# A change to a kernel

A Trainium2 kernel in Tile. Each change is traced through the code before it is run; then its result is given, and at the end why.

## The inputs

From the reference program:

~~~python
kernel_name = 'mk_gnn_resnorm_d4_gnn_r16_839b92'
~~~

The reference program's inputs, by name, type and shape:

~~~text
x: float32 [6250, 256]
src: int32 [106250]
dst: int32 [106250]
edge_weight: float32 [106250]
L0_gnn_w_self: float32 [256, 256]
L0_gnn_w_neigh: float32 [256, 256]
L1_gnn_W1: float32 [3, 256, 256]
L1_gnn_b1: float32 [3, 256]
L1_gnn_W2: float32 [3, 256, 256]
L1_gnn_b2: float32 [3, 256]
L1_gnn_eps: float32 [3]
L1_gnn_gamma: float32 [3, 256]
L1_gnn_beta: float32 [3, 256]
L2_gnn_W_gc: float32 [256, 256]
L2_gnn_b_gc: float32 [256]
L2_gnn_W_res: float32 [256, 256]
L2_gnn_b_res: float32 [256]
L2_gnn_Wg: float32 [256, 64]
L2_gnn_bg: float32 [64]
L2_gnn_w1: float32 [64, 256, 512]
L2_gnn_b1: float32 [64, 512]
L2_gnn_w2: float32 [64, 512, 256]
L2_gnn_b2: float32 [64, 256]
L2_gnn_gamma: float32 [256]
L2_gnn_beta: float32 [256]
L3_gnn_weight: float32 [256, 256]
L3_gnn_learnable_diag: float32 [256]
L3_gnn_bias: float32 [256]
~~~

## The kernel

This version passes the check below. Parts that the changes do not touch are left out, as marked.

~~~python
from contextlib import ExitStack
import concourse.bass as bass
import concourse.tile as tile
from concourse import mybir
from concourse._compat import with_exitstack
F32 = mybir.dt.float32
F16 = mybir.dt.float16
BF = mybir.dt.bfloat16
U8 = mybir.dt.uint8
I32 = mybir.dt.int32
U32 = mybir.dt.uint32
AF = mybir.ActivationFunctionType
OP = mybir.AluOpType
PSUM = bass.MemoryType.PSUM
DRAM = bass.MemoryType.DRAM
N = 6250
NT = 49
NP = NT * 128
LAST = N - (NT - 1) * 128
E = 106250
EP = 125
EC = E // EP
CT = 19
W = CT * 128
NET = (E + 127) // 128
D = 256
H = 512
NX = 64
CAP = 1024
WPK = 2 * H + 4 * D + 4 + D
ND = 26
DENSE = [b for b in range(NT) if (b + 1) * ND // NT > b * ND // NT]
SPARSE = [b for b in range(NT) if b not in DENSE]
NG = (NT + 5) // 6
HW = NG * 64
RUN = 80
WS = W + RUN
TBL = NT * WS
RR = NT + 2
SORT_STEPS = 9
SORT_RATE = (8, 8, 11, 11)
NB_ALL = 161
NB_SURE = 116
NB_STEP = 9
EPS = 1e-5
LO = 2048.0
SLOTS = NX * CAP
DUMP = SLOTS
DUMPB = SLOTS + 2 * NP
class Banks:
    def __init__(self, pool, same=None, **bufs):
        self.pool, self.same, self.bufs = pool, same or {}, bufs
    def tile(self, shape, dt, name):
        name = self.same.get(name, name)
        return self.pool.tile(shape, dt, name=name, bufs=self.bufs.get(name, 1))
@with_exitstack
def tile_gnn(ctx: ExitStack, tc: tile.TileContext, x, xT, src, dst, ew,
# ... lines 58 to 62 left out
    def dram(name, shape, dt):
        if name in dbg:
            return dbg[name]
        pool = ctx.enter_context(tc.tile_pool(name="d_" + name, bufs=1, space=DRAM))
        return pool.tile(shape, dt, name=name)
# ... lines 68 to 72 left out
    XG = dram("XG", [NP, D], F32)
    LG = dram("LG", [NP, NX], F32)
    X3 = dram("X3", [NP, D], F32)
    DG = dram("DG", [NP, 2], F32)
    TS = [dram(f"TS{i}", [NP, 2 * D], F16) for i in range(4)]
    ADJ = dram("ADJ", [ND, 128, NT * 128], F16)
    AGG = dram("AGG", [NP + 128, D], F32)
    REC = dram("REC", [DUMPB + 128, 2], I32)
    YT = dram("YT", [2 * NP + 128, D], F32)
    META = dram("META", [2, 128, 2], I32)
    SRT = dram("SRT", [2 * TBL + 2 * RR * RUN, 1], F32)
    SP = [mybir.EngineType.SP]
    cp = ctx.enter_context(tc.tile_pool(name="consts", bufs=1))
    gps = ctx.enter_context(tc.tile_pool(name="gps", bufs=1, space=PSUM))
    sop = ctx.enter_context(tc.tile_pool(name="sop", bufs=2))
    def bcast(pool, src_ap, n, name, eng=None):
        t = pool.tile([128, n], F32, name=name)
        (eng or nc.sync).dma_start(t, bass.AP(tensor=src_ap.tensor, offset=src_ap.offset, ap=[[0, 128], [1, n]]))
        return t
    def wload(pool, src_ap, n, name):
        t = pool.tile([128, 2, n], F32, name=name)
        nc.scalar.dma_start(t, src_ap.rearrange("(k p) n -> p k n", p=128))
        return t
    iofi = cp.tile([128, 128], I32, name="iofi")
    nc.gpsimd.iota(iofi, pattern=[[1, 128]], base=0, channel_multiplier=0)
    iopi = cp.tile([128, 2], I32, name="iopi")
    nc.gpsimd.iota(iopi, pattern=[[128, 2]], base=0, channel_multiplier=1)
    iof = cp.tile([128, 128], F32, name="iof")
    nc.vector.tensor_copy(iof, iofi)
    iof16 = cp.tile([128, 128], F16, name="iof16")
    nc.gpsimd.iota(iof16, pattern=[[1, 128]], base=0, channel_multiplier=0, allow_small_or_imprecise_dtypes=True)
    iop = cp.tile([128, 2], F32, name="iop")
    nc.vector.tensor_copy(iop, iopi)
    ones = cp.tile([128, 128], F32, name="ones")
    nc.vector.memset(ones, 1.0)
    ones16 = cp.tile([128, 128], F16, name="ones16")
    nc.vector.memset(ones16, 1.0)
    ident = cp.tile([128, 128], F32, name="ident")
    nc.vector.tensor_scalar(ident, iof, iop[:, 0:1], None, op0=OP.is_equal)
    below16 = cp.tile([128, 128], F16, name="below16")
    nc.vector.tensor_scalar(below16, iof, iop[:, 0:1], None, op0=OP.is_gt)
    epsc = cp.tile([128, 1], F32, name="epsc")
    nc.vector.memset(epsc, EPS)
    rowm = cp.tile([128, 1], F32, name="rowm")
    nc.vector.tensor_scalar(rowm, iop[:, 0:1], float(LAST), None, op0=OP.is_lt)
    onesl = cp.tile([128, 128], F32, name="onesl")
    nc.vector.tensor_scalar(onesl, ones, rowm, None, op0=OP.mult)
    edges = cp.tile([128, NT, CT], I32, name="edges")
    dloc = cp.tile([128, NT, CT], F32, name="dloc")
    prow_i = cp.tile([1, 64], I32, name="prow_i")
    bad_i = cp.tile([1, 1], I32, name="bad_i")
    flags = cp.tile([128, 6], F32, name="flags")
    nc.vector.memset(flags, 0.0)
    rs = cp.tile([128, NT, 2], F32, name="rs")
    rsl = cp.tile([128, NT], F32, name="rsl")
    vals = cp.tile([128, NT, 2], F32, name="vals")
    acc = [cp.tile([128, NX], F16, name=f"acc{i}") for i in range(2)]
    bad2_i = cp.tile([1, 1], I32, name="bad2_i")
    over = cp.tile([128, NT], F32, name="over")
    wgt = cp.tile([128, NT, CT], F32, name="wgt")
    slo = cp.tile([128, NT, CT], F32, name="slo")
    hix = cp.tile([128, NT, CT], F16, name="hix")
    zero16 = cp.tile([128, 2 * NT], F16, name="zero16")
    nc.vector.memset(zero16, 0.0)
    recv = cp.tile([128, 2, 2], I32, name="recv")
    nc.gpsimd.iota(recv, pattern=[[NP, 2], [0, 2]], base=0, channel_multiplier=1)
    nc.gpsimd.iota(recv[:, :, 0], pattern=[[0, 2]], base=0, channel_multiplier=1)
    P = {}
    s_x = ExitStack()
    xa = s_x.enter_context(tc.tile_pool(name="xa", bufs=1))
    P["xs"] = [[xa.tile([128, 2 * D], F16, name=f"xa{a}") for a in range(NT)], None]
    with tc.tile_pool(name="prep", bufs=1) as pp, tc.tile_pool(name="prep_ps", bufs=1, space=PSUM) as pps:
        di = pp.tile([EP, EC + 1], I32, name="di")
        nc.sync.dma_start(di, bass.AP(tensor=dst.tensor, offset=dst.offset, ap=[[EC, EP], [1, EC + 1]]))
        df = pp.tile([EP, EC + 1], F32, name="df")
        nc.vector.tensor_copy(df, di)
        tile0 = pp.tile([128, 64], F32, name="tile0")
        nc.vector.tensor_scalar(tile0, iof[:, :64], 128.0, None, op0=OP.mult)
        has = pp.tile([EP, 64], F32, name="has")
        nc.vector.tensor_scalar(has, tile0[:EP], df[:, 0:1], None, op0=OP.is_gt)
        nxt = pp.tile([EP, 64], F32, name="nxt")
        nc.vector.tensor_scalar(nxt, tile0[:EP], df[:, EC:EC + 1], None, op0=OP.is_gt)
        nc.vector.tensor_tensor(has, has, nxt, OP.subtract)
        cnt = pp.tile([64, 4], F32, name="cnt")
        nc.vector.memset(cnt, 0.0)
        t128 = pp.tile([64, 1], F32, name="t128")
        nc.vector.tensor_scalar(t128, iop[:64, 0:1], 128.0, None, op0=OP.mult)
        for h in range(2):
            a, z = h * 512, min(EC, h * 512 + 512)
            sel = pps.tile([64, 512], F32, name="sel", bufs=2)
            nc.tensor.matmul(sel[:, :z - a], has, df[:, a:z], start=True, stop=True)
            jn = pp.tile([64, 512], F32, name="jn")
            nc.vector.tensor_scalar(jn[:, :z - a], sel[:, :z - a], t128, None, op0=OP.is_lt, op1=OP.add,
                                    accum_out=cnt[:, h:h + 1])
        wh = pp.tile([EP, 2], F32, name="wh")
        nc.vector.tensor_scalar(wh[:, 0:1], iop[:EP, 0:1], float(EC), None, op0=OP.mult)
        nc.vector.memset(wh[:, 1:2], 1.0)
        whp = pps.tile([64, 2], F32, name="whp")
# ... lines 171 to 175 left out
        prp = pps.tile([1, 64], F32, name="prp")
        nc.tensor.transpose(prp, cnt[:, 2:3], ident[:64, :64])
        prow = pp.tile([1, 64], F32, name="prow")
        nc.vector.tensor_copy(prow, prp)
        nc.vector.tensor_copy(prow_i, prow)
        def tile_edges(b):
            v = nc.values_load(prow_i[0:1, b:b + 1], engines=SP, min_val=0, max_val=E,
                               skip_runtime_bounds_check_because="a count of edges")
            dl = cp.tile([128, CT], I32, name="dl", bufs=4)
            for t, a in ((edges[:, b, :], src), (dl, dst), (wgt[:, b, :], ew)):
                nc.sync.dma_start(t, a[bass.ds(v, W)].rearrange("(p c) -> p c", c=CT))
            nc.vector.tensor_scalar(dloc[:, b, :], dl, float(128 * b), None, op0=OP.subtract)
        def tile_sources(pool, b):
            hi = pool.tile([128, 7, CT], I32, name="hi", bufs=2)
            nc.vector.tensor_scalar(hi, edges[:, b:b + 7, :], 7, None, op0=OP.arith_shift_right)
            nc.vector.scalar_tensor_tensor(slo[:, b:b + 7, :], hi, -128.0, edges[:, b:b + 7, :], op0=OP.mult, op1=OP.add)
            no = pool.tile([128, 7, CT], F32, name="no", bufs=2)
            nc.vector.tensor_scalar(no, dloc[:, b:b + 7, :], 127.5, 1000.0, op0=OP.is_gt, op1=OP.mult)
            nc.vector.tensor_tensor(hix[:, b:b + 7, :], hi, no, OP.add)
        for b in range(NT):
            tile_edges(b)
        junk = pp.tile([EP, EC], F32, name="junk")
        nc.vector.tensor_tensor(junk, df[:, :EC], df[:, 1:], OP.is_gt)
        nc.vector.reduce_sum(flags[:EP, 0:1], junk, mybir.AxisListType.X)
        wide = pp.tile([1, NT], F32, name="wide")
        nc.vector.memset(prow[:, NT:NT + 1], float(E))
        nc.vector.tensor_tensor(wide, prow[:, 1:NT + 1], prow[:, :NT], OP.subtract)
        nc.vector.tensor_scalar(wide, wide, float(W), None, op0=OP.is_gt)
        nc.vector.reduce_sum(flags[0:1, 1:2], wide, mybir.AxisListType.X)
        for b in range(0, NT, 7):
            tile_sources(pp, b)
    def init_tables(pool):
        rp = pool.tile([128, SLOTS // 128, 2], I32, name="rp", bufs=1)
        nc.gpsimd.memset(rp, 0)
        nc.gpsimd.iota(rp[:, :, 1], pattern=[[0, SLOTS // 16384], [1, 128]], base=2 * NP, channel_multiplier=0)
        nc.sync.dma_start(REC[0:SLOTS, :].rearrange("(p j) w -> p j w", p=128), rp)
        rq = pool.tile([128, 2], I32, name="rq")
        nc.gpsimd.memset(rq, 0)
        nc.gpsimd.iota(rq[:, 1:2], pattern=[[0, 1]], base=2 * NP, channel_multiplier=1)
        nc.sync.dma_start(REC[DUMPB:, :], rq)
        nc.vector.memset(acc[0], 0.0)
    def init_sort(pool):
        n = (2 * TBL + 127) // 128
        z = pool.tile([128, n], F32, name="sz", bufs=1)
        nc.vector.memset(z, 0.0)
        nc.sync.dma_start(SRT[:128 * n, :].rearrange("(p j) w -> p (j w)", p=128), z)
    def init_y(pool):
        zt = pool.tile([128, 2 * D], F32, name="zt", bufs=1)
        nc.vector.memset(zt, 0.0)
        for k in range(NT):
            nc.sync.dma_start(YT[256 * k:256 * (k + 1), :].rearrange("(p a) d -> p (a d)", p=128), zt)
        nc.sync.dma_start(YT[2 * NP:, :], zt[:, :D])
    def one_hot(pool, v, w, name, bufs, dt=F16, io=None):
        n = v.shape[1]
        t = pool.tile([128, n, w], dt, name=name, bufs=bufs)
        nc.vector.tensor_tensor(t, (iof16 if io is None else io)[:, None, :w].to_broadcast([128, n, w]),
                                v[:, :, None].to_broadcast([128, n, w]), OP.is_equal)
        return t
    def init_runs():
        m = sop.tile([128, 2 * RR], F32, name="ru_m", bufs=1)
        f = sop.tile([128, 2 * RR], F32, name="ru_f", bufs=1)
# ... lines 237 to 241 left out
        P["pass"] = sop.tile([128, 2 * RR], F32, name="ru_p", bufs=1)
        nc.vector.tensor_scalar(P["pass"], f, iop[:, 0:1], None, op0=OP.is_equal)
        ex = sop.tile([128, 1], F32, name="ru_e", bufs=1)
        nc.vector.tensor_scalar(ex, iop[:, 0:1], NT - 0.5, None, op0=OP.is_gt)
        nc.vector.tensor_scalar(m, f, 0.0, ex, op0=OP.is_equal, op1=OP.mult)
        nc.vector.tensor_tensor(P["pass"], P["pass"], m, OP.add)
        P["main"] = sop.tile([128, 1], F32, name="ru_k", bufs=1)
        nc.vector.tensor_scalar(P["main"], ex, -1.0, 1.0, op0=OP.mult, op1=OP.add)
        half = sop.tile([128, 1], F32, name="ru_h", bufs=1)
        nc.vector.tensor_scalar(half, iop[:, 0:1], RR - 0.5, None, op0=OP.is_gt)
        row = sop.tile([128, 1], F32, name="ru_r", bufs=1)
        nc.vector.scalar_tensor_tensor(row, half, float(-RR), iop[:, 0:1], op0=OP.mult, op1=OP.add)
        P["step"] = sop.tile([128, 2], F32, name="ru_c", bufs=1)
# ... lines 255 to 259 left out
        P["dump"] = sop.tile([128, 1], F32, name="ru_d", bufs=1)
        nc.vector.tensor_scalar(P["dump"], iop[:, 0:1], float(RUN), float(2 * TBL), op0=OP.mult, op1=OP.add)
        at = sop.tile([128, 2], F32, name="at", bufs=2)
# ... lines 263 to 268 left out
        P["left"] = sop.tile([128, CT, CT], F16, name="ru_l", bufs=1)
        nc.vector.tensor_tensor(P["left"], iof16[:, :CT, None].to_broadcast([128, CT, CT]),
                                iof16[:, None, :CT].to_broadcast([128, CT, CT]), OP.is_gt)
    def sort_stream():
        S = {}
        def ranks1(b):
            S["ha"] = one_hot(sop, hix[:, b, :], NT, "ha", 1)
        def ranks2(b):
            S["pre"] = gps.tile([128, NT], F32, name="pre")
            for c in range(CT):
                nc.tensor.matmul(S["pre"], below16, S["ha"][:, c, :], start=(c == 0), stop=(c == CT - 1))
        def ranks3(b):
            h = hix[:, b, :]
            eq = sop.tile([128, CT, CT], F16, name="eq", bufs=1)
# ... lines 283 to 285 left out
            own = sop.tile([128, CT], F32, name="own", bufs=1)
            nc.vector.reduce_sum(own, eq, mybir.AxisListType.X)
            jk = sop.tile([128, CT, NT], F16, name="sj", bufs=1)
            nc.vector.tensor_tensor(jk, S["ha"], S["pre"][:, None, :].to_broadcast([128, CT, NT]), OP.mult)
            rk = sop.tile([128, CT], F32, name="rk", bufs=1)
            nc.vector.reduce_sum(rk, jk, mybir.AxisListType.X)
            nc.vector.tensor_tensor(rk, rk, own, OP.add)
            S["rk"] = rk
        def places(b):
            rk = S["rk"]
            t = sop.tile([128, 6, CT], F32, name="pl", bufs=1)
# ... lines 297 to 308 left out
            nc.vector.scalar_tensor_tensor(neg, rk, 3 * RUN - 0.5, neg, op0=OP.is_gt, op1=OP.add)
            nc.vector.reduce_sum(over[:, b:b + 1], neg, mybir.AxisListType.X)
            v1 = sop.tile([128, CT], F32, name="v1", bufs=1)
            nc.vector.scalar_tensor_tensor(v1, dloc[:, b, :], 128.0, slo[:, b, :], op0=OP.mult, op1=OP.add)
            nc.vector.tensor_scalar(v1, v1, float(16384 * b + 1), None, op0=OP.add)
            S["sp"], S["jp"], S["v1"] = sp, jp, v1
        def hots(b, a, z):
            o = one_hot(sop, S["sp"][:, a:z], RR, "so", 1)
            sv = sop.tile([128, z - a, 2, RR], F32, name="sv", bufs=1)
            for k, v in enumerate((S["v1"], wgt[:, b, :])):
                nc.vector.tensor_tensor(sv[:, :, k, :], o, v[:, a:z, None].to_broadcast([128, z - a, RR]), OP.mult)
            S["sv"] = sv
            S["jm"] = one_hot(sop, S["jp"][:, a:z], RUN, "jm", 1, F32, iof)
        def runs(b, a, z):
            if a == 0:
                S["run"] = gps.tile([2 * RR, RUN], F32, name="pre")
            for c in range(a, z):
                nc.tensor.matmul(S["run"], S["sv"][:, c - a].rearrange("p k r -> p (k r)"), S["jm"][:, c - a, :],
                                 start=(c == 0), stop=(c == CT - 1))
        def hots1(b):
            hots(b, 0, 10)
        def runs1(b):
            runs(b, 0, 10)
        def hots2(b):
            hots(b, 10, CT)
        def runs2(b):
            runs(b, 10, CT)
        def out1(b):
            at = P["at"]
            run = sop.tile([2 * RR, RUN], F32, name="run", bufs=3)
            nc.scalar.activation(run, S["run"], AF.Copy)
            cnt = sop.tile([RR, 2], F32, name="cnt", bufs=2)
            jk = sop.tile([RR, RUN], F32, name="cj", bufs=1)
            nc.vector.tensor_scalar(jk, run[:RR], 0.0, None, op0=OP.is_gt, op1=OP.add, accum_out=cnt[:, 1:2])
            u = sop.tile([RR, 2], F32, name="u", bufs=2)
            nc.vector.tensor_scalar(u, at[:RR], P["main"][:RR], None, op0=OP.mult)
            nc.vector.tensor_tensor(u[:, 0:1], u[:, 0:1], cnt[:, 1:2], OP.add)
            ok = sop.tile([128, 2], F32, name="ok2", bufs=2)
            n = 2 * RR
            nc.vector.tensor_tensor(ok[:n, 0:1], at[:n, 0:1], at[:n, 1:2], OP.is_le)
            nc.vector.tensor_tensor(ok[:n, 1:2], at[:n, 0:1], P["dump"][:n], OP.subtract)
            nc.vector.tensor_tensor(ok[:n, 1:2], ok[:n, 1:2], ok[:n, 0:1], OP.mult)
            nc.vector.tensor_tensor(ok[:n, 1:2], ok[:n, 1:2], P["dump"][:n], OP.add)
            ix = sop.tile([128, 1], I32, name="rix", bufs=3)
# ... lines 353 to 356 left out
        def out2(b):
            n = 2 * RR
            st = gps.tile([n, 2], F32, name="pre")
            nc.tensor.matmul(st, P["pass"][:RR, :n], S["u"], start=True, stop=True)
            at = sop.tile([128, 2], F32, name="at", bufs=2)
            nc.vector.tensor_tensor(at[:n], st, P["step"][:n], OP.add)
            P["at"] = at
        for b in range(NT):
            for f in (ranks1, ranks2, ranks3, places, hots1, runs1, hots2, runs2, out1, out2):
                f(b)
                if f is not out1:
                    yield
        fl = sop.tile([128, 1], F32, name="fl", bufs=1)
        nc.vector.reduce_sum(fl, over, mybir.AxisListType.X)
        fp = gps.tile([1, 1], F32, name="pre")
        nc.tensor.matmul(fp, ones[:, 0:1], fl, start=True, stop=True)
        bb = sop.tile([1, 2], F32, name="bb", bufs=1)
# ... lines 374 to 377 left out
    def scales(deg):
        for k in range(2):
            nc.vector.tensor_scalar(rs[:, :, k], deg[:, k, :], 1.0, None, op0=OP.max)
        nc.scalar.activation(rs, rs, AF.Sqrt)
        nc.vector.reciprocal(rs, rs)
        nc.vector.tensor_scalar(rsl, rs[:, :, 1], 1.0 / LO, None, op0=OP.mult)
        nc.sync.dma_start(DG.rearrange("(a p) w -> p a w", p=128), rs)
    def degree_stream(ps):
        hist = ps.tile([128, 2, NT], F32, name="hist")
        P["hist"] = hist
        nc.tensor.matmul(hist.rearrange("p k a -> p (k a)"), ones16, zero16, start=True, stop=False, skip_group_check=True)
        for b in range(NT):
            a = one_hot(sop, hix[:, b, :], NT, "hh", 1)
            for k in range(2 if b in DENSE else 1):
                for c0, c1 in ((0, 10), (10, CT)):
                    r = one_hot(sop, (slo, dloc)[k][:, b, c0:c1], 128, "hr", 1)
                    yield
                    for c in range(c0, c1):
                        to, w = ((hist[:, 0, :], a[:, c, :]), (hist[:, 1, b:b + 1], ones16[:, 0:1]))[k]
                        nc.tensor.matmul(to, r[:, c - c0, :], w, start=False, stop=False, skip_group_check=True)
                    yield
        deg = sop.tile([128, 2, NT], F32, name="deg", bufs=1)
        nc.vector.tensor_copy(deg, hist)
        scales(deg)
        tot = ps.tile([128, NT], F32, name="g1")
        nc.tensor.matmul(tot, ones, deg[:, 0, :], start=True, stop=True)
        ov = sop.tile([128, NT], F32, name="ov", bufs=1)
        nc.vector.tensor_scalar(ov, tot, float(W), None, op0=OP.is_gt)
        nc.vector.reduce_sum(flags[:, 2:3], ov, mybir.AxisListType.X)
        fp = ps.tile([1, 6], F32, name="g1")
        nc.tensor.matmul(fp, ones[:, 0:1], flags, start=True, stop=True)
        fs = sop.tile([1, 8], F32, name="fs", bufs=1)
        nc.vector.tensor_scalar(fs[:, :6], fp, 0.0, None, op0=OP.not_equal)
        nc.vector.reduce_sum(fs[:, 6:7], fs[:, :6], mybir.AxisListType.X)
        nc.vector.tensor_scalar(fs[:, 7:8], fs[:, 6:7], 1.0, None, op0=OP.min)
        nc.vector.tensor_copy(bad_i, fs[:, 7:8])
        yield
    def transposed(wk, ps, rows, name):
        pt = ps.tile([128, 2, 128], F32, name="pt")
        for k in range(2):
            nc.tensor.transpose(pt[:, k, :], rows[:, k * 128:(k + 1) * 128], ident)
        t = wk.tile([128, 2, 128], F32, name=name)
        nc.scalar.activation(t, pt, AF.Copy)
        return t
    def product(ps, pairs, n=D, name="g2"):
        p = ps.tile([128, n], F32, name=name)
        m = [(a, w, k) for a, w in pairs for k in range(2)]
        for i, (a, w, k) in enumerate(m):
            nc.tensor.matmul(p, a[:, k, :], w[:, k, :], start=(i == 0), stop=(i == len(m) - 1))
        return p
    def stats(wk, t):
        st = wk.tile([128, 6], F32, name="st")
        nc.vector.bn_stats(st, t)
        mv = wk.tile([128, 2], F32, name="mv")
        nc.vector.bn_aggr(mv, st)
        r = wk.tile([128, 1], F32, name="r")
        nc.scalar.activation(r, mv[:, 1:2], AF.Sqrt, bias=epsc)
        nc.vector.reciprocal(r, r)
        return mv[:, 0:1], r
    def normed(wk, t, name):
        m, r = stats(wk, t)
        o = wk.tile([128, D], F32, name=name)
        nc.vector.tensor_scalar(o, t, m, r, op0=OP.subtract, op1=OP.mult)
        return o
    def rows(t, o):
        return t[o:o + 128, :] if isinstance(o, int) else t[bass.ds(o, 128), :]
    def load(wk, t, o, name, n=D):
        a = wk.tile([128, n], F32, name=name)
        nc.sync.dma_start(a, rows(t, o))
        return a
    def split(wk, v, b, par, table, scale=1.0):
        x = P["xs"][par][b]
        nc.scalar.activation(x[:, :D], v, AF.Copy)
        vs = wk.tile([128, D], F32, name="vs")
        nc.scalar.activation(vs, v, AF.Copy, scale=LO)
        nc.vector.scalar_tensor_tensor(x[:, D:], x[:, :D], -LO, vs, op0=OP.mult, op1=OP.add)
        nc.scalar.dma_start(rows(table, 128 * b), x)
    def pre0(wk, o):
        xr = load(wk, x, o, "xr")
        xt = wk.tile([128, 2, 128], F32, name="xt")
        cols = xT[:, o:o + 128] if isinstance(o, int) else xT[:, bass.ds(o, 128)]
        nc.sync.dma_start(xt, cols.rearrange("(k p) n -> p k n", p=128))
        return xr, xt
    def stage0(wk, ps, o, agg, pre):
        xr, xt = pre
        a = wk.tile([128, D], F32, name="a")
# ... lines 464 to 468 left out
        sq = wk.tile([128, D], F32, name="vs")
        ss = wk.tile([128, 1], F32, name="ss")
# ... lines 471 to 474 left out
        y = wk.tile([128, D], F32, name="y")
        nc.vector.scalar_tensor_tensor(y, p, ss, xr, op0=OP.mult, op1=OP.add)
# ... lines 477 to 480 left out
    def low(wk, agg, scale):
        t = wk.tile([128, D], F32, name="tl")
        nc.scalar.activation(t, agg[:, D:], AF.Copy, scale=scale)
        return t
    def pre1(tin, l):
        def f(wk, o):
            h = load(wk, tin, o, "h")
            hb = wk.tile([128, D], F32, name="hb")
            nc.vector.tensor_tensor(hb, h, P["b2", l], OP.add)
            x1 = load(wk, X1, o, "xr") if l == 2 else None
            return h, hb, x1
        return f
    def stage1(l, tout):
        def f(wk, ps, o, agg, pre):
            h, hb, x1 = pre
            z = wk.tile([128, D], F32, name="a")
# ... lines 497 to 505 left out
            p1 = ps.tile([128, 2, 128], F32, name="g1")
# ... lines 507 to 510 left out
            m1 = wk.tile([128, 2, 128], F32, name="m1")
# ... lines 512 to 515 left out
            t = wk.tile([128, D], F32, name="y")
            nc.vector.tensor_tensor(t, p2, hb, OP.add)
            m, r = stats(wk, t)
            u = wk.tile([128, D], F32, name="tl")
            nc.vector.scalar_tensor_tensor(u, t, m, P["ga", l], op0=OP.subtract, op1=OP.mult)
            nc.vector.scalar_tensor_tensor(u, u, r, P["be", l], op0=OP.mult, op1=OP.add)
            hn = wk.tile([128, D], F32, name="x1")
# ... lines 523 to 531 left out
            x2s = wk.tile([128, D], F32, name="tl")
# ... lines 533 to 540 left out
    def pre2(wk, o):
        return load(wk, X2, o, "h")
    def stage2(wk, ps, o, agg, x2):
        m = wk.tile([128, D], F32, name="a")
# ... lines 545 to 555 left out
        xg = wk.tile([128, D], F32, name="y")
# ... lines 557 to 562 left out
        lg = wk.tile([128, NX], F32, name="lg", bufs=6 if isinstance(o, int) else 1)
# ... lines 564 to 571 left out
    def route(wk, ps, b, lg):
        mx = wk.tile([128, 8], F32, name="mx")
        nc.vector.max(mx, lg)
        ix = wk.tile([128, 8], U32, name="ix")
        nc.vector.max_index(ix, mx, lg)
        nc.vector.tensor_copy(vals[:, b, :], mx[:, 0:2])
        ef = wk.tile([128, 2], F32, name="ef")
        nc.vector.tensor_copy(ef, ix[:, 0:2])
        oh = wk.tile([128, NX], F16, name="oh")
# ... lines 581 to 584 left out
        pre = ps.tile([128, NX], F32, name="g1")
        nc.tensor.matmul(pre, below16, oh, start=True, stop=False)
        nc.tensor.matmul(pre, ones16, acc[b % 2], start=False, stop=True)
        rk = wk.tile([128, 2], F32, name="rk")
        jk = wk.tile([128, NX], F32, name="jk")
# ... lines 590 to 593 left out
        ok = wk.tile([128, 2], F32, name="ok")
# ... lines 595 to 597 left out
        dump = wk.tile([128, 2], F32, name="dump")
        for k in range(2):
            nc.vector.tensor_scalar(dump[:, k:k + 1], iop[:, 0:1], float(DUMP + k * NP + 128 * b), None, op0=OP.add)
        sl = wk.tile([128, 2], F32, name="sl")
# ... lines 602 to 605 left out
        si = wk.tile([128, 2], I32, name="si", bufs=4)
        nc.vector.tensor_copy(si, sl)
        rc = wk.tile([128, 2, 2], I32, name="rc", bufs=4)
# ... lines 609 to 616 left out
    def pre3(wk, o):
        x3 = load(wk, X3, o, "h")
        xb = wk.tile([128, D], F32, name="hb")
        nc.vector.tensor_tensor(xb, x3, P["b3"], OP.add)
        return x3, xb
    def stage3(wk, ps, o, agg, pre):
        x3, xb = pre
        e = wk.tile([128, D], F32, name="a")
# ... lines 625 to 630 left out
        y = wk.tile([128, D], F32, name="y")
# ... lines 632 to 635 left out
    def hop():
        for g in list(live):
            if next(g, live) is live:
                live.remove(g)
    def finish():
        while live:
            hop()
    def gathers(wk, gp, ps, table, wgt, tiles, pre, stage, degrees=False):
        f16 = table.dtype == F16
        n = 2 * D if f16 else D
        for b in tiles:
            pr = pre(wk, 128 * b)
            agg = ps.tile([128, n], F32, name="agg")
            for c in range(CT):
                g = gp.tile([128, n], table.dtype, name="g")
                nc.gpsimd.indirect_dma_start(
                    out=g, out_offset=None, in_=table,
                    in_offset=bass.IndirectOffsetOnAxis(ap=edges[:, b, c:c + 1], axis=0))
                s = gp.tile([128, 128], table.dtype, name="s", bufs=6)
                io = iof16[:, :128] if f16 else iof
                if wgt is not None:
                    nc.vector.tensor_scalar(s, io, dloc[:, b, c:c + 1], wgt[:, b, c:c + 1],
                                            op0=OP.is_equal, op1=OP.mult)
                else:
                    nc.vector.tensor_scalar(s, io, dloc[:, b, c:c + 1], None, op0=OP.is_equal)
                nc.tensor.matmul(agg, s, g, start=(c == 0), stop=(c == CT - 1))
                if degrees:
                    nc.tensor.matmul(P["hist"][:, 1, b:b + 1], s, ones16[:, 0:1], start=False, stop=False,
                                     skip_group_check=True)
                if c == CT - 1:
                    live.append(stage(wk, ps, 128 * b, agg, pr))
                yield
    def products(wk, ap, ps, par, pre, stage):
        for j, b in enumerate(DENSE):
            pr = pre(wk, 128 * b)
            agg = ps.tile([128, 2 * D], F32, name="agg")
            for a in range(NT):
                if a % 7 == 0:
                    m = ap.tile([128, 7, 128], F16, name="m")
                    nc.sync.dma_start(m.rearrange("p a d -> p (a d)"), ADJ[j, :, a * 128:(a + 7) * 128])
                nc.tensor.matmul(agg, m[:, a % 7, :], P["xs"][par][a], start=(a == 0), stop=(a == NT - 1))
                if a == NT - 1:
                    live.append(stage(wk, ps, 128 * b, agg, pr))
                yield
    def counts(bp, ps):
        iow = bp.tile([128, 2 * HW], F16, name="iow", bufs=1)
        nc.gpsimd.iota(iow, pattern=[[1, 2 * HW]], base=-HW, channel_multiplier=0, allow_small_or_imprecise_dtypes=True)
        nd = len(DENSE)
        got = bp.tile([128, 2, 5 * nd], F32, name="got", bufs=1)
        nc.vector.memset(got, 0.0)
        big = bp.tile([128, nd, 3], F32, name="bbig", bufs=1)
        for j, b in enumerate(DENSE):
            hi = bp.tile([128, CT], I32, name="bhi")
            nc.vector.tensor_scalar(hi, edges[:, b, :], 7, None, op0=OP.arith_shift_right)
            gi = bp.tile([128, CT], I32, name="bgi")
            nc.vector.tensor_scalar(gi, hi, 43.0, None, op0=OP.mult)
            nc.vector.tensor_scalar(gi, gi, 8, None, op0=OP.arith_shift_right)
            dg = bp.tile([128, CT], F32, name="bdg")
            nc.vector.scalar_tensor_tensor(dg, gi, -6.0, hi, op0=OP.mult, op1=OP.add)
            va = bp.tile([128, CT], F32, name="bva")
            nc.vector.memset(va, 1.0)
            t = bp.tile([128, CT], F32, name="bt")
# ... lines 698 to 700 left out
            ky = bp.tile([128, CT], F32, name="bky")
# ... lines 702 to 707 left out
            ps_q = [ps.tile([128, 4, 128], F32, name="bq", bufs=4) for q in range(3)]
            for c in range(CT):
                r = bp.tile([128, 128], BF, name="br", bufs=4)
                nc.vector.tensor_scalar(r, iof16[:, :128], slo[:, b, c:c + 1], va[:, c:c + 1], op0=OP.is_equal, op1=OP.mult)
                v = bp.tile([128, 2 * HW], BF, name="bv", bufs=4)
                nc.vector.tensor_scalar(v, iow, ky[:, c:c + 1], None, op0=OP.is_equal)
                for q in range(3):
                    ng = min(4, NG - 4 * q)
                    nc.tensor.matmul(ps_q[q][:, :ng, :], r, v[:, 512 * q:512 * q + 128 * ng],
                                     start=(c == 0), stop=(c == CT - 1))
                yield
            m = bp.tile([128, NT, 128], F16, name="bm", bufs=1)
            mv = m[:, :NT - 1, :].rearrange("p (g t e) d -> p g t e d", t=3, e=2)
            for q in range(3):
                ng = min(4, NG - 4 * q)
                nc.vector.reduce_max(big[:, j, q:q + 1], ps_q[q][:, :ng, :], mybir.AxisListType.XY)
                pi = bp.tile([128, 4, 128], I32, name="bpi", bufs=2)
                nc.scalar.activation(pi[:, :ng, :], ps_q[q][:, :ng, :], AF.Copy)
                for e in range(2):
                    dgs = bp.tile([128, 4, 128], I32, name="bds", bufs=2)
# ... lines 728 to 736 left out
                    elif not e:
                        nc.scalar.activation(m[:, NT - 1:, :], by[:, :ng, 0, :], AF.Copy,
                                             accum_out=got[:, 0, 5 * j + 4:5 * j + 5])
                yield
            nc.sync.dma_start(ADJ[j], m.rearrange("p a d -> p (a d)"))
        s2 = bp.tile([128, 2], F32, name="bs2", bufs=1)
        nc.vector.reduce_sum(s2, got, mybir.AxisListType.X)
        nc.vector.tensor_tensor(flags[:, 4:5], s2[:, 0:1], s2[:, 1:2], OP.subtract)
        nc.vector.tensor_scalar(big, big, float(2 ** 24), None, op0=OP.is_ge)
        nc.vector.reduce_sum(flags[:, 5:6], big, mybir.AxisListType.XY)
    def weave(parts, every):
        done = [0] * len(parts)
        total = max(n for _, n in parts)
        i = 0
        for k in range(total):
            for j, (g, n) in enumerate(parts):
                while done[j] * total < (k + 1) * n:
                    next(g, None)
                    done[j] += 1
                    i += 1
                    if i % every == 0:
                        hop()
    def slow_layer(wk, ps, table, weighted, pre, stage, src=src, dst=dst):
        z = wk.tile([128, D], F32, name="y")
        nc.vector.memset(z, 0.0)
        with tc.For_i(0, NP + 128, 128) as i:
            nc.sync.dma_start(rows(AGG, i), z)
        with tc.For_i(0, NET * 128, 128) as i:
            si = wk.tile([128, 1], I32, name="ssi")
            nc.sync.dma_start(si, src[bass.ds(i, 128)].rearrange("(p c) -> p c", c=1))
            di = wk.tile([128, 1], I32, name="sdi")
            nc.sync.dma_start(di, dst[bass.ds(i, 128)].rearrange("(p c) -> p c", c=1))
            dr = wk.tile([1, 128], I32, name="sdr")
            nc.sync.dma_start(dr, dst[bass.ds(i, 128)].rearrange("(p c) -> p c", p=1))
            sf = wk.tile([128, 1], F32, name="ssf")
            nc.vector.tensor_scalar(sf, si, float(NP - 1), None, op0=OP.min)
            sg = wk.tile([128, 1], I32, name="ssg")
            nc.vector.tensor_copy(sg, sf)
            g = wk.tile([128, D], F32, name="a")
            nc.gpsimd.indirect_dma_start(out=g, out_offset=None, in_=table,
                                         in_offset=bass.IndirectOffsetOnAxis(ap=sg, axis=0))
            if weighted:
                wt = wk.tile([128, 1], F32, name="swt")
                nc.sync.dma_start(wt, ew[bass.ds(i, 128)].rearrange("(p c) -> p c", c=1))
                nc.vector.tensor_scalar(g, g, wt, None, op0=OP.mult)
            df = wk.tile([128, 1], F32, name="sdf")
            nc.vector.tensor_copy(df, di)
            drf = wk.tile([1, 128], F32, name="sdrf")
            nc.vector.tensor_copy(drf, dr)
            pb = ps.tile([128, 128], F32, name="g1")
            nc.tensor.matmul(pb, ones[0:1, :], drf, start=True, stop=True)
            eq = wk.tile([128, 128], F32, name="seq")
            nc.vector.tensor_scalar(eq, pb, df, None, op0=OP.is_equal)
            before = wk.tile([128, 128], F32, name="sbf")
            nc.vector.tensor_scalar(before, iof, iop[:, 0:1], None, op0=OP.is_lt)
            nb = wk.tile([128, 1], F32, name="snb")
            jk = wk.tile([128, 128], F32, name="sjk")
            nc.vector.tensor_tensor(jk, eq, before, OP.mult)
            nc.vector.reduce_sum(nb, jk, mybir.AxisListType.X)
            first = wk.tile([128, 2], F32, name="sfi")
            nc.vector.tensor_scalar(first[:, 0:1], nb, 0.5, None, op0=OP.is_lt)
            nc.vector.tensor_scalar(first[:, 1:2], df, float(N), None, op0=OP.is_lt)
            nc.vector.tensor_tensor(first[:, 0:1], first[:, 0:1], first[:, 1:2], OP.mult)
            dump = wk.tile([128, 1], F32, name="sdu")
# ... lines 801 to 803 left out
            ix = wk.tile([128, 1], I32, name="six")
            nc.vector.tensor_copy(ix, df)
            pm = ps.tile([128, D], F32, name="g2")
            nc.tensor.matmul(pm, eq, g, start=True, stop=True)
            old = wk.tile([128, D], F32, name="xr")
# ... lines 809 to 811 left out
            nc.gpsimd.indirect_dma_start(out=AGG, out_offset=bass.IndirectOffsetOnAxis(ap=ix, axis=0),
                                         in_=old, in_offset=None)
        with tc.For_i(0, NP, 128) as i:
            a = load(wk, AGG, i, "x2")
            for _ in stage(wk, ps, i, a, pre(wk, i)):
                pass
    def slow_degrees(wk, ps):
        deg = wk.tile([128, 2, NT], F32, name="sdeg")
        nc.vector.memset(deg, 0.0)
        with tc.For_i(0, NET * 128, 128) as i:
            no = wk.tile([128, 1], F32, name="sno")
            for k, arr in ((1, dst), (0, src)):
                v = wk.tile([128, 1], I32, name="ssi")
                nc.sync.dma_start(v, arr[bass.ds(i, 128)].rearrange("(p c) -> p c", c=1))
                hi = wk.tile([128, 1], I32, name="sdi")
                nc.vector.tensor_scalar(hi, v, 7, None, op0=OP.arith_shift_right)
                lo = wk.tile([128, 1], F32, name="ssf")
                nc.vector.scalar_tensor_tensor(lo, hi, -128.0, v, op0=OP.mult, op1=OP.add)
                hf = wk.tile([128, 1], F32, name="sdf")
# ... lines 831 to 834 left out
                r = wk.tile([128, 128], F16, name="sro")
                nc.vector.tensor_scalar(r, iof16, lo, None, op0=OP.is_equal)
                a = wk.tile([128, NT], F16, name="sao")
                nc.vector.tensor_scalar(a, iof16[:, :NT], hf, None, op0=OP.is_equal)
                p = ps.tile([128, NT], F32, name="g1")
# ... lines 840 to 846 left out
    P["b1"] = cp.tile([128, 3, 2], F32, name="b1_t")
    nc.scalar.dma_start(P["b1"], b1)
    with s_x:
        with tc.tile_pool(name="wk0", bufs=2) as wk, tc.tile_pool(name="gp0", bufs=22) as gp, \
                tc.tile_pool(name="bp", bufs=2) as bp, tc.tile_pool(name="ps0", bufs=1, space=PSUM) as ps:
            P["w0s"] = wload(wk, w0s, D, "w0s_t")
            P["w0n"] = wload(wk, w0n, D, "w0n_t")
            init_tables(bp)
            init_sort(bp)
            init_y(bp)
            ps0 = Banks(ps, {"g2": "pt"})
            cs = counts(bp, ps)
            weave([(gathers(wk, gp, ps0, x, wgt, range(NT), pre0, stage0), NT * CT), (cs, ND * (CT + 3))], 6)
            for _ in cs:
                pass
            finish()
        with tc.tile_pool(name="xb", bufs=1) as xb, tc.tile_pool(name="wk", bufs=2) as wk, \
                tc.tile_pool(name="wl", bufs=2) as wl, tc.tile_pool(name="gp", bufs=16) as gp, \
                tc.tile_pool(name="ap", bufs=5) as ap, tc.tile_pool(name="ps", bufs=1, space=PSUM) as ps:
            P["xs"][1] = [xb.tile([128, 2 * D], F16, name=f"xb{a}") for a in range(NT)]
# ... lines 867 to 870 left out
            for l in range(3):
# ... lines 872 to 875 left out
                if l < 2:
                    big = [wk.tile([128, D], F32, name=n) for n in ("y", "x1")]
# ... lines 878 to 882 left out
                    bs = wl.tile([128, 1], F32, name="bs", bufs=1)
                    nc.vector.reduce_sum(bs, big[1], mybir.AxisListType.X)
                    nc.vector.tensor_tensor(flags[:, 3:4], flags[:, 3:4], bs, OP.add)
                tin, tout = ((X1, H1), (H1, H2), (H2, None))[l]
                pre, stage = pre1(tin, l), stage1(l, tout)
                parts = [(products(wk, ap, ps1, l % 2, pre, stage), ND * NT),
                         (gathers(wk, gp, ps1, TS[l], None, SPARSE, pre, stage, l == 0), len(SPARSE) * CT),
                         (sorting, SORT_RATE[l] * SORT_STEPS)]
                if l < 2:
                    parts.append((degs, 2 * (NT + ND) + 2))
                weave(parts, 6)
                finish()
# ... lines 895 to 900 left out
            P["bg"] = bcast(wl, bg, NX, "bg_t")
            weave([(products(wk, ap, ps1, 1, pre2, stage2), ND * NT),
                   (gathers(wk, gp, ps1, TS[3], None, SPARSE, pre2, stage2), len(SPARSE) * CT),
                   (sorting, SORT_RATE[3] * SORT_STEPS)], 6)
            finish()
    badv = nc.values_load(bad_i[0:1, 0:1], min_val=0, max_val=1, skip_runtime_bounds_check_because="a flag")
    with tc.If(badv > 0):
        with tc.tile_pool(name="swk", bufs=1) as wk, tc.tile_pool(name="sps", bufs=1, space=PSUM) as ps:
            P["w0s"], P["w0n"] = wload(wk, w0s, D, "W1_t"), wload(wk, w0n, D, "W2_t")
            slow_degrees(wk, ps)
            slow_layer(wk, ps, x, True, pre0, stage0)
            for l in range(3):
                P["W1", l], P["W2", l] = wload(wk, W1[l], D, "W1_t"), wload(wk, W2[l], D, "W2_t")
# ... lines 914 to 923 left out
            slow_layer(wk, ps, X2S, False, pre2, stage2)
            init_tables(wk)
            P["scat"] = []
            for b in range(NT):
                route(wk, ps, b, load(wk, LG, 128 * b, "lg", NX))
    with tc.tile_pool(name="mw", bufs=9) as mw, tc.tile_pool(name="mk", bufs=2) as mk, \
            tc.tile_pool(name="mps", bufs=2, space=PSUM) as ps:
        cn = ps.tile([128, NX], F32, name="pt")
        nc.tensor.matmul(cn, ones16, acc[NT % 2], start=True, stop=True)
        cnt = mk.tile([128, NX], F32, name="cnt", bufs=1)
        nc.vector.tensor_copy(cnt, cn)
        nb = mk.tile([128, NX], F32, name="nb", bufs=1)
# ... lines 936 to 938 left out
        ends = [mk.tile([128, NX], F32, name=f"ends{i}", bufs=1) for i in range(2)]
# ... lines 940 to 947 left out
        mt = mk.tile([128, 2, 2], F32, name="mt", bufs=1)
        mi = mk.tile([128, 2, 2], I32, name="mi", bufs=1)
        jk = mk.tile([128, NX], F32, name="jk")
        tmp = mk.tile([128, 2, 4], F32, name="tmp", bufs=1)
# ... lines 952 to 966 left out
        meta = mk.tile([1, 256, 2], I32, name="meta", bufs=1)
        nc.sync.dma_start(meta, META.rearrange("c p w -> (c p) w").rearrange("(o n) w -> o n w", o=1))
        tot_i = mk.tile([1, 1], I32, name="tot_i", bufs=1)
        nc.vector.tensor_copy(tot_i, end[0:1, NX - 1:NX])
        scat = []
        def block(i):
            ev = nc.values_load(meta[0:1, i, 0:1], engines=SP, min_val=0, max_val=NX - 1,
                                skip_runtime_bounds_check_because="an expert")
            bv = nc.values_load(meta[0:1, i, 1:2], engines=SP, min_val=0, max_val=DUMPB,
                                skip_runtime_bounds_check_because="a row of REC")
            rc = mk.tile([128, 2], I32, name="rc", bufs=12)
            nc.sync.dma_start(rc, REC[bass.ds(bv, 128), :])
            wt = mw.tile([128, WPK], F32, name="wt")
# ... lines 980 to 983 left out
            bb2 = wt[:, 2 * H + 4 * D + 4:]
            yield
            xb = mk.tile([128, D], F32, name="xb", bufs=6)
            nc.gpsimd.indirect_dma_start(out=xb, out_offset=None, in_=XG,
                                         in_offset=bass.IndirectOffsetOnAxis(ap=rc[:, 0:1], axis=0))
            yield
            yield
            yield
            ht = transposed(mk, ps, xb, "ht")
            yield
            p1 = ps.tile([128, 4, 128], F32, name="g1")
            h1 = mk.tile([128, 4, 128], F32, name="h1", bufs=3)
# ... lines 996 to 999 left out
            for c in range(4):
                nc.scalar.activation(h1[:, c, :], p1[:, c, :], AF.Gelu, bias=bb1[:, c:c + 1])
            yield
            yield
            p2 = ps.tile([128, D], F32, name="g2")
            for c in range(4):
                nc.tensor.matmul(p2, h1[:, c, :], w2[:, c, :], start=(c == 0), stop=(c == 3))
            yo = mk.tile([128, D], F32, name="yo", bufs=6)
            nc.vector.tensor_tensor(yo, p2, bb2, OP.add)
            yield
            yield
            st = nc.gpsimd.indirect_dma_start(
                out=YT, out_offset=bass.IndirectOffsetOnAxis(ap=rc[:, 1:2], axis=0), in_=yo, in_offset=None,
                bounds_check=2 * NP - 1, oob_is_err=False)
            for other in scat:
                tc.declare_no_dep(st.ins, other.ins, reason="every token and choice has a row of its own")
            scat.append(st)
        def blocks(numbers, between=lambda: None):
            going = []
            with tc.manual_schedule(engines={mybir.EngineType.PE, mybir.EngineType.Pool}):
                for i in list(numbers) + [None] * 9:
                    if i is not None:
                        going.append(block(i))
                    for n, g in enumerate(reversed(list(going))):
                        if next(g, going) is going:
                            going.remove(g)
                        if n == 4:
                            between()
        def some():
            P["turn"] = P.get("turn", 0) + 1
            next(sorting, None)
# ... lines 1031 to 1033 left out
        for i0 in range(NB_SURE, NB_ALL, NB_STEP):
            scat.clear()
            with tc.If(totv > i0):
                blocks(range(i0, min(i0 + NB_STEP, NB_ALL)))
    with tc.tile_pool(name="bk", bufs=3) as bk, tc.tile_pool(name="bl", bufs=1) as bl, \
            tc.tile_pool(name="bps", bufs=1, space=PSUM) as ps:
        P["bng"] = bcast(bl, bng, D, "bng_t")
        P["bnb"] = bcast(bl, bnb, D, "bnb_t")
        gates = bl.tile([128, NT, 2], F32, name="gates2")
        gd = bl.tile([128, NT], F32, name="gd2")
# ... lines 1044 to 1048 left out
        ys = bl.tile([128, NT, D], F32, name="ys")
        pm = ps.tile([128, D], F32, name="pm")
# ... lines 1051 to 1057 left out
        mean = bl.tile([128, D], F32, name="mean")
        nc.scalar.activation(mean, pm, AF.Copy, scale=1.0 / N)
        pv = ps.tile([128, D], F32, name="pv")
        for b in range(NT):
            nc.vector.tensor_tensor(ys[:, b, :], ys[:, b, :], mean, OP.subtract)
            sq = bk.tile([128, D], F32, name="y0")
            nc.scalar.activation(sq, ys[:, b, :], AF.Square)
            nc.tensor.matmul(pv, onesl if b == NT - 1 else ones, sq, start=(b == 0), stop=(b == NT - 1))
        sc = bl.tile([128, D], F32, name="sc")
# ... lines 1067 to 1069 left out
        for b in range(NT):
            x2 = load(bk, X2, 128 * b, "y1")
            nc.gpsimd.tensor_tensor(x2, x2, P["bnb"], OP.add)
            t = bk.tile([128, D], F32, name="y0")
# ... lines 1074 to 1077 left out
    for _ in sorting:
        pass
    cp3 = ctx.enter_context(tc.tile_pool(name="cp3", bufs=1))
    with tc.tile_pool(name="wk3", bufs=2) as wk, tc.tile_pool(name="gp3", bufs=40) as gp, \
            tc.tile_pool(name="ps3", bufs=1, space=PSUM) as ps:
# ... lines 1083 to 1086 left out
        for b in range(NT):
            v = wk.tile([128, CT], F32, name="l3v", bufs=3)
            nc.sync.dma_start(v, SRT[b * WS:b * WS + W, :].rearrange("(p c) w -> p (c w)", c=CT))
            nc.sync.dma_start(wgt[:, b, :], SRT[TBL + b * WS:TBL + b * WS + W, :].rearrange("(p c) w -> p (c w)", c=CT))
            vi = wk.tile([128, CT], I32, name="l3i", bufs=3)
# ... lines 1092 to 1094 left out
        weave([(gathers(wk, gp, Banks(ps, agg=2), X3, wgt, range(NT), pre3, stage3), NT * CT)], 3)
        finish()
    badv = nc.values_load(bad2_i[0:1, 0:1], min_val=0, max_val=1, skip_runtime_bounds_check_because="a flag")
    with tc.If(badv > 0):
        with tc.tile_pool(name="swk3", bufs=1) as wk, tc.tile_pool(name="sps3", bufs=1, space=PSUM) as ps:
            slow_layer(wk, ps, X3, True, pre3, stage3, src=dst, dst=src)
_INS = ["x", "xT", "src", "dst", "ew", "w0s", "w0n", "W1", "b1", "W2", "b2", "eps1", "gamma", "beta",
# ... lines 1102 to 1107 left out
    def padded(a, n, v):
        a = np.asarray(a)
        o = np.full((n,) + a.shape[1:], v, a.dtype)
        o[:a.shape[0]] = a
        return o
# ... lines 1113 to 1130 left out
def kernel(**inputs):
# ... lines 1132 to 1136 left out
    for name in _INS:
        a = data[name]
        arrays[f"in_{name}_dram"] = a
        args.append(nc.dram_tensor(f"in_{name}_dram", a.shape, mybir.dt.from_np(a.dtype), kind="ExternalInput").ap())
    args.append(nc.dram_tensor("out_0_dram", (NP, D), F32, kind="ExternalOutput").ap())
# ... lines 1142 to 1146 left out
~~~

## The check

Each version is built for the chip and then run in the instruction-level simulator with its race detector on. The run must end, and the outputs must be finite and agree with the reference within bounds. A version can fail by a data race, a semaphore race, a deadlock, NaN or inf, wrong values, a read of memory that it has not written, or a refusal by the build. The simulator fills memory that was never written with NaN and refuses most reads of bytes that still belong to an earlier tile. Tile gives a tile its slot at its first write; tiles of one tag take their slots in the order in which the code first writes them, while other ready work may be reordered; a deadlock over slots is found when the kernel is built.

## Change 1, to the kernel above

~~~diff
--- before.py
+++ after.py
@@ -856,10 +856,13 @@
             init_y(bp)
             ps0 = Banks(ps, {"g2": "pt"})
             cs = counts(bp, ps)
+            ms = tc.manual_schedule(engines={mybir.EngineType.DVE})
+            ms.__enter__()
             weave([(gathers(wk, gp, ps0, x, wgt, range(NT), pre0, stage0), NT * CT), (cs, ND * (CT + 3))], 6)
             for _ in cs:
                 pass
             finish()
+            ms.__exit__(None, None, None)
         with tc.tile_pool(name="xb", bufs=1) as xb, tc.tile_pool(name="wk", bufs=2) as wk, \
                 tc.tile_pool(name="wl", bufs=2) as wl, tc.tile_pool(name="gp", bufs=16) as gp, \
                 tc.tile_pool(name="ap", bufs=5) as ap, tc.tile_pool(name="ps", bufs=1, space=PSUM) as ps:
@@ -890,8 +893,9 @@
                          (sorting, SORT_RATE[l] * SORT_STEPS)]
                 if l < 2:
                     parts.append((degs, 2 * (NT + ND) + 2))
-                weave(parts, 6)
-                finish()
+                with tc.manual_schedule(engines={mybir.EngineType.DVE}):
+                    weave(parts, 6)
+                    finish()
             P["Wgc"] = wload(wl, Wgc, D, "W1_t")
             P["Wres"] = wload(wl, Wres, D, "W2_t")
             P["Wg"] = wload(wl, Wg, NX, "Wg_t")
~~~

### Trace

1. Hunks in order.
- Hunk 1 opens `tc.manual_schedule(engines={mybir.EngineType.DVE})` before the first `weave`, and closes it after `finish()`. It covers the VectorE work of `gathers`, `counts` and `stage0`; tags of `wk0`, `gp0`, `bp` and `ps0` are touched through ordering only.
- Hunk 2 does the same around `weave(parts, 6)` and `finish()` for l = 0, 1, 2. It covers `products`, `gathers`, `pre1`, `stage1`, `sorting` and `degs`.
- No shape, index, bank or operand changes. `blocks` already uses the same call for PE and Pool.

2. Meaning. Inside the block, VectorE instructions stay in the order in which the code writes them, where ready work could previously be reordered. The Trainium skill's PSUM page says the VectorE queue is strict FIFO; with the written order fixed, a VectorE instruction waiting for a slot holds every later one in the block behind it. The question for each hunk is whether a VectorE first write needs a slot whose release depends on a VectorE instruction written later.

3. Hunk 1, `pre0`: `xr` and `xt` are written by `nc.sync.dma_start`, so no VectorE write there takes a slot early.

4. Hunk 1, `s` (bufs=6): VectorE writes `s`, PE reads it, and PE waits for `agg` (one buffer by default in `Banks`) until `stage0` has read it. There are 49·19 = 931 gather steps and 26·22 = 572 count steps, about 1.6 steps per gather, with a hop every 6 steps. At most four or five `s` tiles of the next tile are written before the hop that starts the stage. That fits six slots, provided the stage's first segment reads `agg`; stage0 is partly left out. No cycle is visible here.

5. Hunk 1, `counts`: `br` and `bv` have 4 buffers, each written and then consumed by PE in the same trip. `ps_q` takes 3 of 4 `bq` buffers, and the previous j's `bq` reads are written before the next j begins. Printed lines give an order that can run serially.

6. Hunk 2, `pre1`: `hb = wk.tile([128, D], F32, name="hb")`, then `nc.vector.tensor_tensor(hb, h, P["b2", l], OP.add)`. The first write is on VectorE. The pool `wk` has `bufs=2`, and both `products` and `gathers` are passed the same `wk` and `pre`. The reader is in `stage1`: `nc.vector.tensor_tensor(t, p2, hb, OP.add)`, also VectorE. Do three `hb` tiles become live in written order?

7. Weave numbers at l = 0: products 26·49 = 1274, gathers 23·19 = 437, sorting 8·9 = 72, degs 2·75+2 = 152; total = 1274. At k = 0, products runs `pre` for DENSE[0] and writes hb#1. Gathers then runs `pre` for SPARSE[0], since 0 < 437, and writes hb#2. Both slots are taken.

8. Middle: products reaches a = 48 at k = 48 and appends its stage to `live`; a generator executes nothing until a hop. Before k = 48 the counts are 48 products, ceil(16.46) = 17 gathers, ceil(2.71) = 3 sorting and ceil(5.73) = 6 degs, so i = 74. The product step makes i = 75. The other three have ceilings 17, 3 and 6 at k = 48, so they add nothing. At k = 49 products resumes, enters j = 1 and runs `pre`: hb#3 is written during that step, before i becomes 76. The next hop is at i = 78.

9. Could hb#1 or hb#2 have been released? The gather stage for hb#2 is appended only at its 19th step, about k = 52. The product stage for hb#1 has not executed one line. Both reads of `hb` are therefore written after hb#3's write, whatever yields the missing lines of `stage1` contain.

10. Resulting cycle: hb#3's VectorE add waits for hb#1's slot. That release waits for the VectorE `t = p2 + hb` of DENSE[0], which stands behind the hb#3 add in the fixed order. Without the manual block, the hb#3 add could be placed after that read. With it, no schedule satisfies both.

11. Remaining places: a gathers `pre` meets the same condition later, and l = 1, 2 use the same tags. The final `weave` with `pre2` and `stage2` lies outside the block, and `pre2` only loads by DMA. Values, operands and space are unchanged, and semaphores still come from dependencies.

12. Weighing: the cycle of step 10 is on printed lines and certain on every schedule, at l = 0 around k = 49. Hunk 1 shows nothing as definite, though missing stage0 lines could hide an earlier one of the same kind. A slot deadlock is forecast, found while the kernel is built.

Verdict before the run: it deadlocks (chance of passing: 5 in 100).

### Result

The version deadlocked.

~~~text
DeadlockException: Deadlock detected!
Tile dump_41876 (needed by I-41877, InstTensorScalarPtr from kernel.py::600) is waiting for a slot of tag 'dump' (without tag= or offset=, a tile's tag is its name) of pool 'wk' (bufs=2); all of that tag's slots are held by dump_41488, dump_41526.
Tile rc_42290 (needed by I-42291, InstTensorScalarPtr from kernel.py::609) is waiting for a slot of tag 'rc' (without tag= or offset=, a tile's tag is its name) of pool 'wk' (bufs=4); all of that tag's slots are held by rc_41498, rc_41536, rc_41886, rc_41924.
Tile h_14634 (needed by I-14635, InstDMACopy from kernel.py::446) is waiting for a slot of tag 'h' (without tag= or offset=, a tile's tag is its name) of pool 'wk' (bufs=2); all of that tag's slots are held by h_14356, h_14364.
Tile xr_32500 (needed by I-32501, InstDMACopy from kernel.py::446) is waiting for a slot of tag 'xr' (without tag= or offset=, a tile's tag is its name) of pool 'wk' (bufs=2); all of that tag's slots are held by xr_32255, xr_32265.
Tile W1_t_32239 (needed by I-32240, InstDMACopy from kernel.py::94) is waiting for a slot of tag 'W1_t' (without tag= or offset=, a tile's tag is its name) of pool 'wl' (bufs=2); all of that tag's slots are held by W1_t_14333, W1_t_23509.
Tile W2_t_32241 (needed by I-32242, InstDMACopy from kernel.py::94) is waiting for a slot of tag 'W2_t' (without tag= or offset=, a tile's tag is its name) of pool 'wl' (bufs=2); all of that tag's slots are held by W2_t_14335, W2_t_23511.
Tile b2_t_32243 (needed by I-32244, InstDMACopy from kernel.py::90) is waiting for a slot of tag 'b2_t' (without tag= or offset=, a tile's tag is its name) of pool 'wl' (bufs=2); all of that tag's slots are held by b2_t_14337, b2_t_23513.
Tile ga_t_32245 (needed by I-32246, InstDMACopy from kernel.py::90) is waiting for a slot of tag 'ga_t' (without tag= or offset=, a tile's tag is its name) of pool 'wl' (bufs=2); all of that tag's slots are held by ga_t_14339, ga_t_23515.
[cut]
~~~

## Trying a fix

Step 10 found the cycle. The message meets it one load earlier: `h_14634`, the load feeding hb#3, waits for tag 'h' (bufs=2), held by `h_14356` and `h_14364`. `pre1` must issue no VectorE work; deferring its add to `stage1` needs no extra space. The message is cut.

~~~diff
--- before.py
+++ after.py
@@ -486,12 +486,12 @@
         def f(wk, o):
             h = load(wk, tin, o, "h")
-            hb = wk.tile([128, D], F32, name="hb")
-            nc.vector.tensor_tensor(hb, h, P["b2", l], OP.add)
             x1 = load(wk, X1, o, "xr") if l == 2 else None
-            return h, hb, x1
+            return h, x1
         return f
     def stage1(l, tout):
         def f(wk, ps, o, agg, pre):
-            h, hb, x1 = pre
+            h, x1 = pre
+            hb = wk.tile([128, D], F32, name="hb")
+            nc.vector.tensor_tensor(hb, h, P["b2", l], OP.add)
             z = wk.tile([128, D], F32, name="a")
             if isinstance(o, int):
~~~

With the add in `stage1`, a third `h` load can wait on SP while VectorE reaches the older stage that frees a slot. Product and gather stages start about twelve hops apart within each stream, so two `hb` slots should suffice. Operands and space are unchanged. The risk is a second cycle hidden in left-out stage lines, over PSUM tags such as 'g1' or inside the first block, which the cut message cannot exclude. Passing is more likely than not. Chance of passing: 73 in 100.

The patched version passed the check.

The patched version passed, with both VectorE blocks kept, so neither hides a second slot cycle; it was not run on a chip. The patch cures the fault for the check. It gives up forming `hb` ahead of its stage. Recounted, product stages start about twelve hops apart, but gather stages about fourteen at l = 0 and 1 and thirteen at l = 2, which leaves the `hb` slots more room, not less. "`pre1` must issue no VectorE work" is too strong: more slots for `h` and `hb` could also serve, untested. `pre3` has a like add; were its weave given such a block, the count would have to be made anew there, since that weave runs gathers alone and hops every three steps.

## Why change 1 failed

The rule comes from the code and the message: with VectorE's order fixed, a VectorE instruction that waits for a slot, or for an input whose load waits for one, blocks every later VectorE instruction of the same manual block, including the one that would free that slot. Before the change the scheduler could place the first stage's reads ahead of the third add; that freedom protected the early add in `pre1`.

On a chip. The build stops while the instructions are being ordered, so no program exists and nothing reaches a chip.

The trace in hindsight. Steps 7 to 10 decided it, and recounted, they hold. The question in step 2, which steps 3 and 11 also use, was too narrow: it asked only about first writes on VectorE, while `h` is first written by a DMA and can hold VectorE as an input of the add. The message reports both `h` slots held; which later read holds the first `h` rests on left-out lines of `stage1`.

Steps 4 and 5 rested partly on unseen lines of `stage0` and `counts`. The patched version keeps the first manual block and passes, so the hidden cycle that step 12 allowed for there did not exist.

To carry over. When an engine's order is fixed around interleaved generators, count for each tag on which that engine's instructions depend, by a write, a read or a load that feeds them, whether a tile beyond the last slot is needed in code before the instruction of the same engine on which the release of a slot depends, directly or through another engine.
